# A change to a kernel

A Trainium2 kernel in raw Bass. Each change is traced through the code before it is run; then its result is given, and at the end why.

## The inputs

From the reference program:

~~~python
kernel_name = 'mk_vit_tower_d1_tok_img2048_r4_cd74d9'
~~~

The reference program's inputs, by name, type and shape:

~~~text
x: float32 [16, 256, 64, 2]
L0_tok_log_dt: float32 [256]
L0_tok_B_ri: float32 [256, 64, 2]
L0_tok_inv_A_real: float32 [256, 64]
L0_tok_A_imag: float32 [256, 64]
L0_attn_w_qkv: float32 [512, 1536]
L0_attn_b_qkv: float32 [1536]
L0_attn_pool_q: float32 [4, 512]
L0_attn_w_lm_qkv: float32 [512, 1536]
L0_attn_b_lm_qkv: float32 [1536]
L0_attn_w_lm_out: float32 [512, 512]
L0_attn_b_lm_out: float32 [512]
L0_attn_w_l2t_q: float32 [512, 512]
L0_attn_b_l2t_q: float32 [512]
L0_attn_w_l2t_out: float32 [512, 512]
L0_attn_b_l2t_out: float32 [512]
L0_attn_w_lm_kv: float32 [512, 1024]
L0_attn_b_lm_kv: float32 [1024]
L0_attn_w_out: float32 [512, 512]
L0_attn_b_out: float32 [512]
L0_attn_w_gate: float32 [512, 32]
L0_attn_b_gate: float32 [32]
L0_ffn_w_gate: float32 [2048, 512]
L0_ffn_w_up: float32 [2048, 512]
L0_ffn_w_down: float32 [512, 2048]
~~~

## The kernel

This version passes the check below. Parts that the changes do not touch are left out, as marked.

~~~python
import math
from contextlib import ExitStack, contextmanager
import concourse.bass as bass
import numpy as np
from concourse import mybir
ALU = mybir.AluOpType
ACT = mybir.ActivationFunctionType
AX = mybir.AxisListType
F32 = mybir.dt.float32
BF16 = mybir.dt.bfloat16
FP8 = mybir.dt.float8e4
U32 = mybir.dt.uint32
P = 128
BATCH = 16
TOK = 256
D = 512
NST = 64
H = 32
DH = 16
M = 4
S = 64
NBLK = TOK // S
NL = NBLK * M
ROWS = BATCH * NL
I = 2048
KC = D // P
# ... lines 27 to 29 left out
SCALE = DH ** -0.5
# ... lines 31 to 69 left out
    def __init__(self, eng, sem, per=0, turn=None):
        self.eng, self.sem, self.per, self.turn, self.n = eng, sem, per, turn, 0
# ... lines 72 to 82 left out
    def __init__(self, sem, per=1):
        self.sem, self.per = sem, per
# ... lines 85 to 90 left out
def tokenizer(nc, A, K, consts_d, h_d):
    CH = 16
    CS = 13
    NCH = TOK // CH
    ctx = ExitStack()
    with ctx:
        def sb(name, shape, dt=F32):
            return ctx.enter_context(nc.sbuf_tensor(name, shape, dt))
        def sem(name):
            return nc.alloc_semaphore(name)
# ... lines 101 to 112 left out
        W = sb("tk_w", [P, 2, TOK, 8])
# ... lines 114 to 118 left out
        R, hs = (W[:, k].rearrange("p t b -> p (t b)").rearrange("p (u t a) -> p u t a", u=2, t=CH)
                 for k in range(2))
        ps = [ctx.enter_context(nc.psum_tensor(f"tk_ps{i}", [P, 512], F32)) for i in range(8)]
# ... lines 122 to 153 left out
        block = ctx.enter_context(nc.Block())
        @block.sync
        def _(sp):
            sp.dma_start(cst[:], consts_d).then_inc(s_ld, 16)
            sp.dma_start(ldt[:], A["L0_tok_log_dt"].rearrange("(a p) -> p a", p=P)).then_inc(s_ld, 16)
            sp.dma_start(iar[:], A["L0_tok_inv_A_real"].rearrange("(a p) n -> p a n", p=P)).then_inc(s_ld, 16)
            sp.dma_start(aim[:], A["L0_tok_A_imag"].rearrange("(a p) n -> p a n", p=P)).then_inc(s_ld, 16)
            sp.dma_start(bri[:], A["L0_tok_B_ri"].rearrange("(a p) n r -> p a n r", p=P)).then_inc(s_ld, 16)
# ... lines 162 to 165 left out
            sp.dma_start(K.bias_rows[:, 0:gate0], bias[0:gate0].partition_broadcast(P)).then_inc(K.s_bias, 16)
            sp.dma_start(K.bias_rows[:, gate0 + H:], bias[gate0:].partition_broadcast(P)).then_inc(K.s_bias, 16)
# ... lines 168 to 176 left out
        def _(act):
# ... lines 178 to 239 left out
        def _(dve):
# ... lines 241 to 345 left out
            for ch in range(NCH):
# ... lines 347 to 355 left out
                dve.tensor_tensor(L[:, u, 0, 0:CS], L[:, u, 0, 0:CS], L[:, u, 1, 0:CS], ALU.add).then_inc(l_ready, 1)
                dve.wait_ge(sin_ready, ch + 1)
                dve.wait_ge(s_er, ch // 2 + 1)
                dve.tensor_tensor(R[:, u], nf[:, u], ER[:, t0:t0 + CH], ALU.mult).then_inc(r_ready, 1)
# ... lines 360 to 362 left out
        def _(pe):
# ... lines 364 to 397 left out
class PoolAttention:
    def __init__(self, nc, ctx, name):
        def sb(n, shape, dt=F32):
            return ctx.enter_context(nc.sbuf_tensor(f"{name}_{n}", shape, dt))
        def count(n, per=1):
            return PerTile(nc.alloc_semaphore(f"{name}_{n}"), per)
# ... lines 404 to 409 left out
        self.zeroed = nc.alloc_semaphore(f"{name}_zeroed")
        self.scores = count("scores")
# ... lines 412 to 418 left out
        self.lm = count("lm")
# ... lines 420 to 425 left out
    def vector_max(self, dve, t, bank):
        dve.wait_ge(self.scores.sem, self.scores.upto(t))
# ... lines 428 to 440 left out
    def tensor_transpose(self, pe, t, bank, ident):
        pe.wait_ge(self.prob.sem, self.prob.upto(t))
        pe.transpose(bank[:, P:2 * P], self.pa[:].rearrange("p b s -> p (b s)"), ident).then_inc(self.ptp.sem, 1)
# ... lines 444 to 455 left out
    def vector_pick(self, dve, t, bank, headm, out):
        dve.wait_ge(self.sums.sem, self.sums.upto(t))
        dve.wait_ge(self.lm.sem, self.lm.done(t, 1))
# ... lines 459 to 464 left out
        ins.then_inc(self.lm.sem, 1)
def attention_local(nc, A, K, h_s, q_s, k_s, v_s, o_s):
    ctx = ExitStack()
    with ctx:
        def sb(name, shape, dt=F32):
            return ctx.enter_context(nc.sbuf_tensor("al_" + name, shape, dt))
        def sem(name):
            return nc.alloc_semaphore("al_" + name)
# ... lines 473 to 479 left out
        bias_rows = K.bias_rows
# ... lines 481 to 491 left out
        xn = sb("xn", [P, 2, D])
# ... lines 493 to 512 left out
        ps = ctx.enter_context(nc.psum_tensor("al_ps", [P, 8, 512], F32))
        s_w = sem("s_w")
# ... lines 515 to 531 left out
        s_bits = sem("bits")
# ... lines 533 to 552 left out
        block = ctx.enter_context(nc.Block())
        @block.sync
        def _(sp):
            for q in (*hx_in, *v_out, *qk_out, *o_out):
                q.credit(sp)
            for T in range(2):
                sp.dma_start(hx[:, T], h_s[T * P:(T + 1) * P, 0]).then_inc(hx_in[T].sem, 16)
            wv = A["L0_attn_w_qkv"].rearrange("(c p) n -> p c n", p=P)
            sp.dma_start(w[:, :, 2 * D:gate0], wv[:, :, 2 * D:gate0]).then_inc(s_w, 16)
            sp.dma_start(w[:, :, gate0 + H:], wv[:, :, gate0:]).then_inc(s_w, 16)
            sp.dma_start(w[:, :, gate0:gate0 + H], A["L0_attn_w_gate"].rearrange("(c p) n -> p c n", p=P)
                         ).then_inc(s_w, 16)
# ... lines 565 to 574 left out
            def weights(n):
                sp.wait_ge(wv_r.sem, wv_r.done(n, 1))
                for u, x in enumerate(weight_sources(n)):
                    sp.dma_start(qwt[:, u], x).then_inc(wq_in.sem, 16)
            weights(0)
            for n in (1, 2):
                for T in range(2):
                    sp.wait_ge(xn_r.sem, xn_r.upto((n - 1) * 2 + T))
                    sp.dma_start(hx[:, T], h_s[T * P:(T + 1) * P, n]).then_inc(hx_in[T].sem, 16)
            def element(i, last=False):
                for T in range(2):
                    t = i * 2 + T
                    row = lambda x: x[bass.ds(t, 1)].rearrange("a p d -> (a p) d")
                    if last and T == 1:
                        sp.wait_ge(q_p.sem, q_p.upto(t))
                        bias = A["L0_attn_b_lm_qkv"]
                        sp.dma_start(K.weights(0, 3 * D), A["L0_attn_w_lm_qkv"].rearrange("(c p) n -> p c n", p=P)
                                     ).then_inc(K.s_lm, 16)
                        sp.dma_start(K.lm_b[:, 0:2 * KC], bias[0:2 * D].rearrange("(c p) -> p c", p=P)
                                     ).then_inc(K.s_lm, 16)
                        sp.dma_start(K.lm_b[:, 2 * KC:], bias[2 * D:].partition_broadcast(P)).then_inc(K.s_lm, 16)
# ... lines 596 to 600 left out
                    sp.dma_start(row(q_s), qT[:, T].rearrange("p c t -> p (c t)")).then_inc(qk_out[T].sem, 16)
# ... lines 602 to 610 left out
                    sp.dma_start(row(o_s), o[:, T]).then_inc(o_out[T].sem, 16)
# ... lines 612 to 624 left out
        def _(pool):
# ... lines 626 to 629 left out
            def rope_sums(t):
                for part, ready, free, out in ((1, kr_r, kT_p, ks_r), (0, qr_r, qT_p, qs_r)):
# ... lines 632 to 634 left out
                    pool.tensor_tensor(qk[:, part * D:(part + 1) * D].rearrange("p (h d) -> p h d", d=DH), r1[:, heads],
                                       r2[:, heads], ALU.add).then_inc(out.sem, 1)
# ... lines 637 to 669 left out
        def _(act):
# ... lines 671 to 675 left out
            def turned(t, T):
# ... lines 677 to 682 left out
            def values(t, i, T):
                act.wait_ge(vg_a.sem, vg_a.upto(t))
                act.wait_ge(v_out[T].sem, v_out[T].done(i, 1))
                act.activation(v[:, T, 0:half], ps[:, 2, 0:half], ACT.Copy)
                act.wait_ge(qr_r.sem, qr_r.done(t, 1))
                act.activation(tg[:], ps[:, 2, half:half + H], ACT.Tanh, scale=0.5).then_inc(tg_r.sem, 1)
                act.wait_ge(vg_b.sem, vg_b.upto(t))
                act.activation(v[:, T, half:], ps[:, 3, 0:half], ACT.Copy).then_inc(vs_r.sem, 1)
# ... lines 691 to 698 left out
            def key_bias():
                act.activation(ps[:, 5], bias_rows[:, D:2 * D], ACT.Copy).then_inc(bk_r.sem, 1)
            def query_bias():
                act.activation(ps[:, 4], bias_rows[:, 0:D], ACT.Copy).then_inc(bq_r.sem, 1)
            def value_bias():
                act.activation(ps[:, 2, 0:half + H], bias_rows[:, 2 * D:gate0 + H], ACT.Copy)
                act.activation(ps[:, 3, 0:half], bias_rows[:, gate0 + H:], ACT.Copy).then_inc(bv_r.sem, 1)
            act.wait_ge(s_bits, 1)
# ... lines 707 to 773 left out
        def _(dve):
# ... lines 775 to 803 left out
            def gates(t, i, T):
                dve.wait_ge(tg_r.sem, tg_r.upto(t))
                dve.wait_ge(o_out[T].sem, o_out[T].done(i, 1))
                dve.tensor_scalar(omg[:, T], tg[:], -0.5, 0.5, ALU.mult, ALU.add)
                dve.tensor_scalar(o[:, T, D:], tg[:], 0.5, 0.5, ALU.mult, ALU.add)
# ... lines 809 to 833 left out
            dve.tensor_scalar(pqs[:], pqs[:], SCALE, None, ALU.mult).then_inc(s_set, 1)
# ... lines 835 to 892 left out
        def _(pe):
# ... lines 894 to 908 left out
            def values(t, T):
                pe.wait_ge(xT_r.sem, xT_r.upto(t))
                pe.wait_ge(bv_r.sem, bv_r.upto(t))
                project(ps[:, 2, 0:half + H], T, slice(2 * D, gate0 + H)).then_inc(vg_a.sem, 1)
                project(ps[:, 3, 0:half], T, slice(gate0 + H, 3 * D + H)).then_inc(vg_b.sem, 1)
            for bank in (2, 3, 5, 4):
                ins = pe.matmul(ps[:, bank], K.identb[:], caus[:].rearrange("p h s -> p (h s)"), start=True, stop=True)
            ins.then_inc(s_bits, 1)
# ... lines 917 to 919 left out
            pe.wait_ge(s_w, 16 * 3)
# ... lines 921 to 927 left out
            def element(i, last=False):
                for T in range(2):
# ... lines 930 to 946 left out
                    ins.then_inc(att.scores.sem, 1)
# ... lines 948 to 955 left out
                    for k in range(KC):
                        for b in range(2):
                            for g in range(4):
                                rows = slice(32 * g, 32 * g + 32)
# ... lines 960 to 993 left out
def landmark_attention(nc, A, K, k_s, v_s):
    ctx = ExitStack()
    with ctx:
        def sb(name, shape, dt=F32):
            return ctx.enter_context(nc.sbuf_tensor("la_" + name, shape, dt))
        def sem(name):
            return nc.alloc_semaphore("la_" + name)
        c = K.c
        ident = c("ident")
        w, wo, wq = K.weights(0, 3 * D), sb("wo", [P, KC, D]), sb("wq", [P, KC, D])
        bqk, bv = K.lm_b[:, 0:2 * KC], K.lm_b[:, 2 * KC:]
        bo, bq = sb("bo", [P, KC]), sb("bq", [P, KC])
# ... lines 1006 to 1016 left out
        ps = ctx.enter_context(nc.psum_tensor("la_ps", [P, 8, 512], F32))
        s_w, s_w2 = K.s_lm, sem("w2_in")
        s_set, s_qk_p, s_qk, s_kbd, s_v_p, s_v = (sem(n) for n in ("set", "qkp", "qkc", "kbdc", "vp", "vc"))
        s_s, s_mx, s_sub, s_exp, s_pt, s_pta, s_pv, s_rd, s_lo = (sem(n) for n in (
            "s", "mxc", "sub", "exp", "pt", "pta", "pv", "rd", "loc"))
        s_lot, s_lotc, s_op, s_lm, s_qp, s_q = (sem(n) for n in ("lot", "lotc", "op", "lm", "qp", "qc"))
        block = ctx.enter_context(nc.Block())
        @block.sync
        def _(sp):
            sp.dma_start(wo[:], A["L0_attn_w_lm_out"].rearrange("(c p) n -> p c n", p=P)).then_inc(s_w2, 16)
            sp.dma_start(bo[:], A["L0_attn_b_lm_out"].rearrange("(c p) -> p c", p=P)).then_inc(s_w2, 16)
            sp.dma_start(wq[:], A["L0_attn_w_l2t_q"].rearrange("(c p) n -> p c n", p=P)).then_inc(s_w2, 16)
            sp.dma_start(bq[:], A["L0_attn_b_l2t_q"].rearrange("(c p) -> p c", p=P)).then_inc(s_w2, 16)
            for i in range(2):
                sp.dma_start(K.lt_k[:, i].rearrange("p t c d -> p t (c d)"),
                             k_s[2 * i:2 * i + 2].rearrange("a p d -> p a d")).then_inc(K.s_lt[i], 16)
                sp.dma_start(K.lt_v[:, i], v_s[2 * i:2 * i + 2].rearrange("a p d -> p a d")).then_inc(K.s_lt[2 + i], 16)
            sp.wait_ge(s_v_p, 2)
            bias = A["L0_attn_b_lm_kv"]
            sp.dma_start(K.weights(0, D), A["L0_attn_w_l2t_out"].rearrange("(c p) n -> p c n", p=P)
                         ).then_inc(K.s_lk, 16)
            sp.dma_start(K.weights(D, 2 * D), A["L0_attn_w_lm_kv"].rearrange("(c p) n -> p c n", p=P)
                         ).then_inc(K.s_lk, 16)
            sp.dma_start(K.lk_b[:, 0:KC], A["L0_attn_b_l2t_out"].rearrange("(c p) -> p c", p=P)).then_inc(K.s_lk, 16)
            sp.dma_start(K.lk_b[:, KC:2 * KC], bias[0:D].rearrange("(c p) -> p c", p=P)).then_inc(K.s_lk, 16)
            sp.dma_start(K.lk_b[:, 2 * KC:], bias[D:].partition_broadcast(P)).then_inc(K.s_lk, 16)
        @block.scalar
        def _(act):
            act.wait_ge(s_w, 48)
            for m in range(2 * KC):
                act.wait_ge(s_qk_p, m + 1)
                act.activation(qkT[:, m], ps[:, m, 0:ROWS], ACT.Identity, bias=bqk[:, m:m + 1]).then_inc(s_qk, 1)
            def exp(n):
                for g in range(4):
                    act.wait_ge(s_sub, 4 * n + g + 1)
                    act.activation(p[:, n % 2, g], p[:, n % 2, g], ACT.Exp).then_inc(s_exp, 1)
            exp(0)
            for n in range(4):
                for g in range(4):
                    act.wait_ge(s_pt, 4 * n + g + 1)
                    act.activation(pT[:, n % 2, g], ps[:, 4 * (n % 2) + g], ACT.Copy).then_inc(s_pta, 1)
                if n < 3:
                    exp(n + 1)
            for R in range(2):
                act.wait_ge(s_lot, R + 1)
                act.activation(loT[:, :, R * P:(R + 1) * P], ps[:, R].rearrange("p (c t) -> p c t", c=KC), ACT.Copy
                               ).then_inc(s_lotc, 1)
        @block.vector
        def _(dve):
            dve.tensor_scalar(kpar[:], c("par"), SCALE, None, ALU.mult).then_inc(s_set, 1)
# ... lines 1067 to 1075 left out
            dve.wait_ge(s_w, 48)
            for R in range(2):
                dve.wait_ge(s_v_p, R + 1)
                dve.tensor_tensor(v[:, R, :, 0:DH], ps[:, R].rearrange("p (h d) -> p h d", d=DH),
                                  bv[:].rearrange("p (h d) -> p h d", d=DH), ALU.add).then_inc(s_v, 1)
# ... lines 1081 to 1093 left out
            def outputs(n):
                R, hf, u = n // 2, n % 2, n % 2
# ... lines 1096 to 1111 left out
            for m in range(KC):
                dve.wait_ge(s_op, m + 1)
                dve.scalar_tensor_tensor(K.lmfT[:, m], ps[:, 4 + m, 0:ROWS], bo[:, m:m + 1], K.lmfT[:, m],
                                         ALU.add, ALU.add).then_inc(s_lm, 1)
            for m in range(KC):
                dve.wait_ge(s_qp, m + 1)
                dve.tensor_scalar(K.l2qT[:, :, m], ps[:, m, 0:ROWS].rearrange("p (i r) -> p i r", r=NL), bq[:, m:m + 1],
                                  SCALE, ALU.add, ALU.mult).then_inc(s_q, 1)
        @block.tensor
        def _(pe):
            pe.wait_ge(s_w, 48)
# ... lines 1123 to 1127 left out
            for R in range(2):
                pe.wait_ge(s_qk, R + 1)
# ... lines 1130 to 1135 left out
            pe.wait_ge(s_v, 2)
            def scores(n):
                R, hf, u = n // 2, n % 2, n % 2
                if n >= 2:
                    pe.wait_ge(s_lo, n - 1)
                for g in range(4):
                    pe.matmul(ps[:, 4 * u + g], K.identb[:], mask[:].rearrange("p a k -> p (a k)"), start=True,
                              stop=False, skip_group_check=True)
                for j in range(2):
                    for g in range(4):
                        rows = slice(32 * g, 32 * g + 32)
                        cc = 2 * hf + j
                        ins = pe.matmul(ps[:, 4 * u + g, j * 256:(j + 1) * 256], qkT[rows, cc, R * P:(R + 1) * P],
                                        kbd[rows, cc, R].rearrange("p r k -> p (r k)"), start=False, stop=True,
                                        skip_group_check=True)
                ins.then_inc(s_s, 1)
# ... lines 1152 to 1155 left out
            for n in range(4):
                R, hf, u = n // 2, n % 2, n % 2
# ... lines 1158 to 1181 left out
            for m in range(KC):
# ... lines 1183 to 1185 left out
                ins.then_inc(s_op, 1)
            pe.wait_ge(s_lm, KC)
# ... lines 1188 to 1192 left out
def landmarks_from_tokens(nc, K, k_s, v_s):
    ctx = ExitStack()
    with ctx:
        def sb(name, shape, dt=F32):
            return ctx.enter_context(nc.sbuf_tensor("lt_" + name, shape, dt))
        def sem(name):
            return nc.alloc_semaphore("lt_" + name)
# ... lines 1200 to 1208 left out
        ps = ctx.enter_context(nc.psum_tensor("lt_ps", [P, 7, 512], F32))
# ... lines 1210 to 1212 left out
        s_k, s_v = K.s_lt[0:2], K.s_lt[2:4]
        s_zero, s_ql, s_sc, s_max, s_exp, s_rec, s_norm, s_tr, s_copy, s_sum, s_lmx, s_pick, s_still = (sem(n) for n in (
            "zero", "ql", "sc", "max", "exp", "rec", "norm", "tr", "copy", "sums", "lmxr", "pick", "still"))
        block = ctx.enter_context(nc.Block())
        @block.sync
        def _(sp):
            for i in range(2, BATCH):
                u = i % 2
                sp.wait_ge(s_sc, i - 1)
                sp.dma_start(kT[:, u].rearrange("p t c d -> p t (c d)"),
                             k_s[2 * i:2 * i + 2].rearrange("a p d -> p a d")).then_inc(s_k[u], 16)
                sp.wait_ge(s_sum, i - 1)
                sp.dma_start(v[:, u], v_s[2 * i:2 * i + 2].rearrange("a p d -> p a d")).then_inc(s_v[u], 16)
        @block.gpsimd
        def _(pool):
            pool.memset(still[:], 0.0).then_inc(s_still, 1)
            pool.memset(pT[:], 0.0).then_inc(s_zero, 1)
        @block.scalar
        def _(act):
# ... lines 1232 to 1257 left out
        def _(dve):
# ... lines 1259 to 1305 left out
        def _(pe):
            def scores(i):
                u = i % 2
                pe.wait_ge(s_k[u], 16 * (i // 2 + 1))
                pe.wait_ge(s_ql, i + 1)
                if i >= 2:
                    pe.wait_ge(s_exp, i - 1)
                for y in range(Y):
                    T, b = y // 2, y % 2
                    for k in range(KC):
                        ins = pe.matmul(scores_b(u)[32 * k:32 * k + 32, y * S:(y + 1) * S],
                                        ql[:, u, k, y], kT[:, u, T, k, b * S:(b + 1) * S],
                                        start=True, stop=True)
                ins.then_inc(s_sc, 1)
# ... lines 1320 to 1328 left out
            def sums(i):
                u = i % 2
                pe.wait_ge(s_v[u], 16 * (i // 2 + 1))
# ... lines 1332 to 1340 left out
            def stream():
                for _ in range(2):
                    pe.matmul(ps[:, 6], K.identb[:], still[:], start=True, stop=True)
            pe.wait_ge(s_still, 1)
            for _ in range(4):
                stream()
            scores(0)
            for i in range(BATCH):
                transposes(i)
                stream()
                if i + 1 < BATCH:
# ... lines 1352 to 1409 stand in the diff
    st(eng.tensor_reduce(ebits.bitcast(F32), x, AX.X, ALU.max, apply_absolute_value=True))
    st(eng.tensor_scalar(ebits, ebits, EXP_MASK, None, ALU.bitwise_and))
    st(eng.tensor_scalar(ebits, ebits, float(lo), float(hi), ALU.max, ALU.min))
    st.mark(eng.tensor_scalar(inv.bitcast(U32), ebits, -1.0, float((254 + inv_offset) << 23), ALU.mult, ALU.add))
    st(eng.tensor_scalar(back, ebits.bitcast(F32), 2.0 ** back_offset, None, ALU.mult))
RSQRT_SEED = 0x5F3759DF
def rsqrt_steps(dve, st, var, ve, y, t):
    st(dve.tensor_scalar(ve, var, EPS_LN, None, ALU.add))
    st(dve.tensor_scalar(t.bitcast(U32), ve.bitcast(U32), 1, None, ALU.logical_shift_right))
    st(dve.tensor_scalar(y.bitcast(U32), t.bitcast(U32), -1.0, float(RSQRT_SEED), ALU.mult, ALU.add))
    for _ in range(3):
        st(dve.tensor_tensor(t, y, y, ALU.mult))
        st(dve.scalar_tensor_tensor(t, t, -0.5, ve, ALU.mult, ALU.mult))
        st(dve.scalar_tensor_tensor(y, t, 1.5, y, ALU.add, ALU.mult))
def attention_global(nc, A, K, ctx, ps, h_s, q_s, o_s, gv_s, h1_s):
    def sb(name, shape, dt=F32):
        return ctx.enter_context(nc.sbuf_tensor("ag_" + name, shape, dt))
    def sem(name):
        return nc.alloc_semaphore("ag_" + name)
# ... lines 1429 to 1435 stand in the diff
    qT, gate, o, h = sb("qT", [P, 2, 2, KC, P]), sb("gate", [P, 2, 2, H]), sb("o", [P, 2, 2, D]), sb("h", [P, 2, 2, D])
    floor = sb("floor", [P, 2 * H])
    mx, sm, sg = sb("mx", [P, 2 * H]), sb("sm", [P, 2 * H]), sb("sg", [P, 2 * H])
    p, pT = sb("p", [P, 2, D]), sb("pT", [P, 2, KC, P])
# ... lines 1440 to 1443 left out
    xn, xv = sb("xn", [P, 2, D]), sb("xv", [P, 2, D])
# ... lines 1445 to 1447 left out
    s_w, s_b, s_set, s_d, s_pl, s_bits, bias_r = (sem(n) for n in ("w_in", "b_in", "set", "d", "pl", "bits", "bias"))
    q_in, o_in, h_in, g_in, gv_in = ([sem(f"{n}{u}") for u in range(2)] for n in (
        "q_in", "o_in", "h_in", "g_in", "gv_in"))
    h1_out = sem("h1_out")
    mask_r, eb_r = sem("mask"), sem("eb_r")
    gbk_r, gbd_r, s_p, sub_r, exp_r, sg_r, pt_p, pt_r, pv_p, a2_r, a_r, at_p, at_r = (sem(n) for n in (
# ... lines 1454 to 1460 stand in the diff
        return x[2 * i:2 * i + 2].rearrange("a p d -> p a d")
    def sync(sp):
        def queries(i):
            if i >= 2:
# ... lines 1465 to 1470 stand in the diff
                sp.dma_start(gvr[r * NL:(r + 1) * NL, i % 2], gv_s[i * NL:(i + 1) * NL]).then_inc(gv_in[i % 2], 16)
        def gates(i):
            if i >= 2:
                sp.wait_ge(sg_r, i - 1)
            sp.dma_start(gate[:, i % 2], rows_of(o_s, i)[:, :, D:]).then_inc(g_in[i % 2], 16)
        def local(i):
            if i >= 2:
                sp.wait_ge(a_r, i - 1)
            sp.dma_start(o[:, i % 2], rows_of(o_s, i)[:, :, 0:D]).then_inc(o_in[i % 2], 16)
        def residual(i):
            if i >= 2:
                sp.wait_ge(h1_t, 2 * i - 2)
            sp.dma_start(h[:, i % 2], h_s[:, i].rearrange("(b p) d -> p b d", p=P)).then_inc(h_in[i % 2], 16)
        def store(i):
            sp.wait_ge(h1_t, 2 * i + 2)
            sp.dma_start(rows_of(h1_s, i), h1[:]).then_inc(h1_out, 16)
        def quantized(i):
            sp.wait_ge(xq_r, i + 1)
            for T in range(2):
# ... lines 1490 to 1504 stand in the diff
            if 2 <= j + 3 < BATCH:
                local(j + 3)
            if some(j - 2):
                quantized(j - 2)
            if 2 <= j + 4 < BATCH:
                gates(j + 4)
            if some(j):
                store(j)
            if 2 <= j + 2 < BATCH:
                residual(j + 2)
            if 2 <= j + 5 < BATCH:
                queries(j + 5)
            if 2 <= j + 5 < BATCH:
                values(j + 5)
        quantized(BATCH - 2)
        return quantized
    def gpsimd(pool):
        def scaled(i):
            pool.wait_ge(ex_r, i + 1)
            pool.tensor_tensor(xv[:].rearrange("p t (k s) -> p (t k) s", s=QB),
                               xn[:].rearrange("p t (k s) -> p (t k) s", s=QB),
                               inv[:, :, None].to_broadcast([P, 32, QB]), ALU.mult).then_inc(xv_r, 1)
        def gated_sum(i):
# ... lines 1528 to 1531 left out
            pool.tensor_tensor(a[:], a2[:], o[:, i % 2], ALU.add).then_inc(a_r, 1)
        ps_ = Steps(pool, s_pl)
        def deviations(i):
            pool.wait_ge(mv_r, i + 1)
            for _ in range(3):
                ps_(pool.tensor_tensor(t1[:], y[:], y[:], ALU.mult))
                ps_(pool.tensor_tensor(t1[:], t1[:], ve[:], ALU.mult))
                ps_(pool.tensor_scalar(t1[:], t1[:], -0.5, 1.5, ALU.mult, ALU.add))
# ... lines 1540 to 1554 left out
            if some(j - 1):
                scaled(j - 1)
            if some(j):
                deviations(j)
        quantized(BATCH - 2)
# ... lines 1560 to 1566 stand in the diff
                                     scale=c("headm")[:, n:n + 1])
            ins.then_inc(gbk_r, 1)
        def values(i):
            act.wait_ge(gv_in[i % 2], 128 * (i // 2 + 1))
            if i:
                act.wait_ge(pv_p, i)
            rows = gvr[:, i % 2].rearrange("p (c h d) -> p c h d", c=KC, h=8)
            for n in range(8):
                ins = act.activation(gvbd[:, :, n], rows[:, :, n], ACT.Copy, scale=c("headm")[:, n:n + 1])
            ins.then_inc(gbd_r, 1)
# ... lines 1577 to 1584 left out
        def rows(i):
# ... lines 1586 to 1589 left out
        def normalised(i):
# ... lines 1591 to 1593 left out
            for T in range(2):
                ins = act.activation(xn[:, T], h1[:, T], ACT.Identity, bias=nmr[:, T:T + 1], scale=y[:, T:T + 1])
            ins.then_inc(xn_r, 1)
        def bias(i, T):
            if i:
# ... lines 1599 to 1604 stand in the diff
        def masked(i):
            if i:
                act.wait_ge(sub_r, i)
            for T in range(2):
# ... lines 1609 to 1617 stand in the diff
                rows(j + 1)
            if some(j + 2):
                probs(j + 2)
            if some(j + 1):
                bias(j + 1, 0)
# ... lines 1623 to 1629 left out
            if some(j + 4):
                keys(j + 4)
            if 0 < j + 3 < BATCH:
                values(j + 3)
        return normalised
    def vector(dve):
# ... lines 1636 to 1639 left out
        def softmax(i):
            dve.wait_ge(s_p, i + 1)
            s3 = ps[:, 0:2].rearrange("p b (h l) -> p (b h) l", l=NL)
            ls(dve.tensor_reduce(mx[:], s3, AX.X, ALU.max))
            ls(dve.tensor_tensor(mx[:].rearrange("p (b h) -> p b h", b=2), mx[:].rearrange(
                "p (b h) -> p b h", b=2), c("rvalid")[:, :, None].to_broadcast([P, 2, H]), ALU.mult))
            if i:
                dve.wait_ge(pt_p, i)
            dve.tensor_tensor(p[:].rearrange("p b (h l) -> p (b h) l", l=NL), s3,
                              mx[:, :, None].to_broadcast([P, 2 * H, NL]), ALU.subtract).then_inc(sub_r, 1)
# ... lines 1650 to 1659 left out
        def gated(i):
# ... lines 1661 to 1664 left out
            dve.tensor_tensor(a2[:].rearrange("p b (h d) -> p (b h) d", d=DH),
                              ps[:, 4:6].rearrange("p b (h d) -> p (b h) d", d=DH),
                              sg[:, :, None].to_broadcast([P, 2 * H, DH]), ALU.mult).then_inc(a2_r, 1)
        def residual(i, T):
            dve.wait_ge(op_p, 2 * i + T + 1)
            if T == 0:
                dve.wait_ge(h_in[i % 2], 16 * (i // 2 + 1))
                if i:
                    dve.wait_ge(h1_out, 16 * i)
                    dve.wait_ge(xn_r, i)
            dve.tensor_tensor(h1[:, T], ps[:, op_bank[T]], h[:, i % 2, T], ALU.add).then_inc(h1_t, 1)
            dve.wait_ge(h1_t, 2 * i + T + 1)
            ls.mark(dve.bn_stats(bn[:, T], h1[:, T]))
        def statistics(i):
# ... lines 1679 to 1684 left out
            ls(dve.tensor_scalar(ve[:], mv[:, :, 1], EPS_LN, None, ALU.add))
            if i:
                dve.wait_ge(xn_r, i)
            dve.tensor_scalar(y[:].bitcast(U32), ve[:].bitcast(U32), -0.5, float(RSQRT_SEED), ALU.mult, ALU.add
                              ).then_inc(mv_r, 1)
        def block_maxima(i):
            dve.wait_ge(xn_r, i + 1)
            ls(dve.tensor_reduce(eb[:].bitcast(F32), blocks(xn[:]), AX.X, ALU.max, apply_absolute_value=True))
        def exponents(i):
# ... lines 1694 to 1699 left out
            dve.tensor_scalar(inv[:].bitcast(U32), eb[:], -1.0, float((254 - 4) << 23), ALU.mult, ALU.add
                              ).then_inc(ex_r, 1)
            dve.tensor_scalar(back[:], eb[:].bitcast(F32), 2.0 ** 4, None, ALU.mult).then_inc(eb_r, 1)
        def quantized(i):
            dve.wait_ge(xv_r, i + 1)
            if i:
                dve.wait_ge(xq_r, i)
# ... lines 1707 to 1713 stand in the diff
                sums(j + 2)
            if some(j - 1):
                block_maxima(j - 1)
            if some(j):
                residual(j, 0)
# ... lines 1719 to 1722 left out
            if some(j):
                residual(j, 1)
                statistics(j)
            if some(j - 1):
                quantized(j - 1)
            if some(j + 3):
# ... lines 1729 to 1737 stand in the diff
                if i == 0:
                    pe.wait_ge(s_w, 16)
            pe.wait_ge(bias_r, 2 * i + T + 1)
            out = ps[:, op_bank[T]]
            for k in range(KC):
                ins = pe.matmul(out, aT[:, T, k], w[:, k], start=False, stop=True, skip_group_check=True)
            ins.then_inc(op_p, 1)
        def turned(src, bank, out):
            for T in range(2):
                for k in range(KC):
                    ins = pe.matmul(ps[:, bank + T, k * P:(k + 1) * P], src[:, T, k * P:(k + 1) * P], ident,
                                    start=(k == 0), stop=True, is_transpose=True, skip_group_check=True)
            ins.then_inc(out, 1)
        def rows(i):
            pe.wait_ge(a_r, i + 1)
            turned(a, 4, at_p)
        def probs(i):
# ... lines 1755 to 1759 left out
            turned(p, 2, pt_p)
        def scores(i):
            pe.wait_ge(q_in[i % 2], 16 * (i // 2 + 1))
            pe.wait_ge(gbk_r, i + 1)
            pe.wait_ge(mask_r, i + 1)
            for T in range(2):
                for k in range(KC):
                    ins = pe.matmul(ps[:, T, k * P:(k + 1) * P], qT[:, i % 2, T, k],
                                    gkbd[:, k].rearrange("p h l -> p (h l)"), start=False, stop=True,
                                    skip_group_check=True)
            ins.then_inc(s_p, 1)
        def sums(i):
            pe.wait_ge(pt_r, i + 1)
            pe.wait_ge(gbd_r, i + 1)
            if i:
                pe.wait_ge(at_r, i)
            for T in range(2):
                for k in range(KC):
# ... lines 1778 to 1784 stand in the diff
            if some(j + 1):
                rows(j + 1)
            if some(j + 2):
                probs(j + 2)
            if some(j + 3):
                scores(j + 3)
# ... lines 1791 to 1793 left out
def ffn(nc, K, ctx, ps, attended, h1_s, out):
    def sb(name, shape, dt=F32):
        return ctx.enter_context(nc.sbuf_tensor("ff_" + name, shape, dt))
    def count(name, per=1):
        return PerTile(nc.alloc_semaphore("ff_" + name), per)
# ... lines 1799 to 1813 left out
    s_d, s_bits = nc.alloc_semaphore("ff_d"), nc.alloc_semaphore("ff_bits")
    s_tick, s_tickp = (nc.alloc_semaphore(f"ff_tick{k}") for k in range(2))
    NU = 4
    def sync(sp, tail):
        for q in (*h1_in, *y_out, *zt_in):
            q.credit(sp)
        def residual(t, T):
            sp.wait_ge(res_r.sem, res_r.done(t, 2))
            sp.wait_ge(attended.h1_out, 16 * (t // 2 + 1))
            sp.dma_start(h1[:, T], h1_s[bass.ds(t, 1)].rearrange("a p d -> (a p) d")).then_inc(h1_in[T].sem, 16)
# ... lines 1824 to 1853 left out
    def scalar(act, tail):
        for q in (sg_r, y_r, res_r):
            q.credit(act)
        act.wait_ge(s_bits, 1)
# ... lines 1858 to 1862 left out
        def residual(i, T):
            act.wait_ge(h1_in[T].sem, h1_in[T].upto(i))
            act.wait_ge(y_r.sem, y_r.done(i * 2 + T, 2))
            act.activation(acc[T], h1[:, T], ACT.Copy).then_inc(res_r.sem, 1)
# ... lines 1867 to 1924 left out
    def tensor(pe):
# ... lines 1926 to 1930 left out
        ins.then_inc(s_bits, 1)
# ... lines 1932 to 1938 left out
        def gates(q, t, hf):
            pe.wait_ge(sg_r.sem, sg_r.done(q, 1))
            if q % NU == 0:
                pe.wait_ge(attended.xt_in, 32 * (q // NU + 1))
            project(gate, K.wgT, g_p, t, hf)
# ... lines 1944 to 1967 left out
        for q in range(2):
            gates(q, 0, q)
# ... lines 1970 to 1976 left out
class Kept:
    def __init__(self, nc, ctx):
        self.cst = ctx.enter_context(nc.sbuf_tensor("cst", [P, NCONST], F32))
        self.identb = ctx.enter_context(nc.sbuf_tensor("identb", [P, P], BF16))
        self.eps = ctx.enter_context(nc.sbuf_tensor("eps", [P, 1], F32))
        self.bias_rows = ctx.enter_context(nc.sbuf_tensor("bias_rows", [P, 3 * D + H], F32))
        self.s_bias = nc.alloc_semaphore("bias_early")
        self.eps_ln = self.eps[:]
    def stages(self, nc, ctx):
        self.gkT = ctx.enter_context(nc.sbuf_tensor("gkT", [P, KC, ROWS], F32))
# ... lines 1987 to 1992 stand in the diff
        a, b = CAT[name]
        return self.cst[:, a:b]
# ... lines 1995 to 2007 stand in the diff
def phase(nc):
    before = nc.snapshot_sems()
    yield
    nc.clear_and_free_semaphores(nc.allocated_since(before))
    nc.all_engine_barrier()
# ... lines 2013 to 2016 left out
def attention_and_ffn(nc, A, K, h_s, q_s, o_s, gv_s, h1_s, out):
    last = BATCH - 1
    with ExitStack() as ctx:
        ps = ctx.enter_context(nc.psum_tensor("af_ps", [P, 8, 512], F32))
        attended = attention_global(nc, A, K, ctx, ps, h_s, q_s, o_s, gv_s, h1_s)
        sync, gpsimd, scalar, vector, tensor = ffn(nc, K, ctx, ps, attended, h1_s, out)
        block = ctx.enter_context(nc.Block())
        @block.sync
        def _(sp):
            quantized = attended.sync(sp)
            sync(sp, lambda j: quantized(last))
        @block.gpsimd
        def _(pool):
            scaled, quantized = attended.gpsimd(pool)
            gpsimd(pool, lambda j: (scaled, quantized)[j](last))
        @block.scalar
        def _(act):
            normalised = attended.scalar(act)
            scalar(act, lambda j: normalised(last))
        @block.vector
        def _(dve):
            block_maxima, exponents, quantized = attended.vector(dve)
            def tail(j):
                if j == 0:
                    block_maxima(last)
                    exponents(last)
                else:
                    quantized(last)
            vector(dve, tail)
        @block.tensor
        def _(pe):
            attended.tensor(pe)
            tensor(pe)
def build(nc, A, consts_d, out):
    def scratch(name, shape, dt=F32):
        return nc.dram_tensor(name, shape, dt, kind="Internal").ap()
    NT = 2 * BATCH
    h_s = scratch("h_s", (TOK, BATCH, D))
    q_s, k_s, v_s = (scratch(n, (NT, P, D)) for n in ("q_s", "k_s", "v_s"))
    o_s = scratch("o_s", (NT, P, D + H))
    with ExitStack() as ctx:
        ctx.enter_context(nc.allow_non_contiguous_dma(reason="a few thousand scalars of parameters"))
        K = Kept(nc, ctx)
        with phase(nc):
            tokenizer(nc, A, K, consts_d, h_s)
        K.stages(nc, ctx)
        gv_s = scratch("gv_s", (ROWS, D))
        with ExitStack() as landmarks:
            K.shared_weights(nc, landmarks)
            with phase(nc):
                attention_local(nc, A, K, h_s, q_s, k_s, v_s, o_s)
            K.early(nc, landmarks)
            with phase(nc):
# ... lines 2070 to 2081 stand in the diff
        'L0_attn_w_lm_kv', 'L0_attn_b_lm_kv', 'L0_attn_w_out', 'L0_attn_b_out', 'L0_attn_w_gate',
        'L0_attn_b_gate', 'L0_ffn_w_gate', 'L0_ffn_w_up', 'L0_ffn_w_down']
_OUTS = [((BATCH, TOK, D), 'float32')]
def kernel(**inputs):
    import numpy as _np
# ... lines 2087 to 2091 left out
    for name in _INS:
        a = _np.ascontiguousarray(inputs[name])
        arrays[f"in_{name}_dram"] = a
        args[name] = nc.dram_tensor(f"in_{name}_dram", a.shape, _mybir.dt.from_np(a.dtype), kind="ExternalInput").ap()
# ... lines 2096 to 2098 left out
    for i, (shape, dtype) in enumerate(_OUTS):
        dt = _mybir.dt.from_np(_np.dtype(dtype))
        outs.append(nc.dram_tensor(f"out_{i}_dram", shape, dt, kind="ExternalOutput").ap())
# ... lines 2102 to 2105 left out
~~~

## The check

Each version is built for the chip and then run in the instruction-level simulator with its race detector on. The run must end, and the outputs must be finite and agree with the reference within bounds. A version can fail by a data race, a semaphore race, a deadlock, NaN or inf, wrong values, a read of memory that it has not written, or a refusal by the build. The simulator fills memory that was never written with NaN and refuses most reads of bytes that still belong to an earlier tile.

## Change 1, to the kernel above

~~~diff
--- before.py
+++ after.py
@@ -1352,58 +1352,6 @@
                     scores(i + 1)
                 stream()
                 sums(i)
-def landmark_keys(nc, A, K, gv_s):
-    ctx = ExitStack()
-    with ctx:
-        def sb(name, shape, dt=F32):
-            return ctx.enter_context(nc.sbuf_tensor("lk_" + name, shape, dt))
-        def sem(name):
-            return nc.alloc_semaphore("lk_" + name)
-        wo, wkv = K.weights(0, D), K.weights(D, 2 * D)
-        bo, bk, bv = K.lk_b[:, 0:KC], K.lk_b[:, KC:2 * KC], K.lk_b[:, 2 * KC:]
-        gv = sb("gv", [P, 2, D])
-        ps = ctx.enter_context(nc.psum_tensor("lk_ps", [P, 8, 512], F32))
-        s_w = K.s_lk
-        s_op, s_lm, s_kp, s_vp, s_v, s_out = (sem(n) for n in ("op", "lm", "kp", "vp", "v", "out"))
-        block = ctx.enter_context(nc.Block())
-        @block.sync
-        def _(sp):
-            for R in range(2):
-                sp.wait_ge(s_v, R + 1)
-                sp.dma_start(gv_s[R * P:(R + 1) * P], gv[:, R]).then_inc(s_out, 16)
-            sp.wait_ge(s_out, 32)
-        @block.vector
-        def _(dve):
-            dve.wait_ge(s_w, 80)
-            for m in range(KC):
-                dve.wait_ge(s_op, m + 1)
-                dve.scalar_tensor_tensor(K.lmfT[:, m], ps[:, m, 0:ROWS], bo[:, m:m + 1], K.lmfT[:, m],
-                                         ALU.add, ALU.add).then_inc(s_lm, 1)
-            for m in range(KC):
-                dve.wait_ge(s_kp, m + 1)
-                dve.tensor_scalar(K.gkT[:, m], ps[:, 4 + m, 0:ROWS], bk[:, m:m + 1], SCALE, ALU.add, ALU.mult)
-            for R in range(2):
-                dve.wait_ge(s_vp, R + 1)
-                dve.tensor_tensor(gv[:, R], ps[:, R], bv, ALU.add).then_inc(s_v, 1)
-        @block.tensor
-        def _(pe):
-            pe.wait_ge(s_w, 80)
-            for m in range(KC):
-                for k in range(KC):
-                    ins = pe.matmul(ps[:, m, 0:ROWS], wo[:, k, m * P:(m + 1) * P], K.roT[:, k],
-                                    start=(k == 0), stop=(k == KC - 1))
-                ins.then_inc(s_op, 1)
-            pe.wait_ge(s_lm, KC)
-            for m in range(KC):
-                for k in range(KC):
-                    ins = pe.matmul(ps[:, 4 + m, 0:ROWS], wkv[:, k, m * P:(m + 1) * P], K.lmfT[:, k],
-                                    start=(k == 0), stop=(k == KC - 1))
-                ins.then_inc(s_kp, 1)
-            for R in range(2):
-                for k in range(KC):
-                    ins = pe.matmul(ps[:, R], K.lmfT[:, k, R * P:(R + 1) * P], wkv[:, k, D:],
-                                    start=(k == 0), stop=(k == KC - 1))
-                ins.then_inc(s_vp, 1)
 EXP_MASK = 0x7F800000
 def block_exponents(eng, st, x, ebits, inv, back, inv_offset, back_offset):
     lo, hi = 3 << 23, 249 << 23
@@ -1429,7 +1377,9 @@
     c = K.c
     ident = c("ident")
     w = sb("w", [P, KC, D])
-    b_rows = sb("b_rows", [P, D])
+    b_rows = K.bias_rows[:, 2 * D:3 * D]
+    wo, wkv = K.weights(0, D), K.weights(D, 2 * D)
+    bo, bk, bv = K.lk_b[:, 0:KC], K.lk_b[:, KC:2 * KC], K.lk_b[:, 2 * KC:]
     gvr = sb("gvr", [P, 2, D])
     gkbd = sb("gkbd", [P, KC, 8, NL])
     gvbd = sb("gvbd", [P, KC, 8, DH])
@@ -1454,7 +1404,10 @@
         "gbk", "gbd", "s", "sub", "exp", "sgr", "ptp", "ptr", "pv", "a2_r", "a_r", "atp", "atr"))
     op_p, h1_t, mv_r, nm_r, xn_r, ex_r, xv_r, x8_r, xq_r, xt_in = (sem(n) for n in (
         "op", "h1t", "mvr", "nmr_r", "xnr", "exr", "xvr", "x8r", "xqr", "xt_in"))
-    op_bank = (2, 6)
+    op_bank, gk_bank = (2, 6), (6, 7, 2, 3)
+    lko_p, lm_r, gk_p, gk_r, gv_p, gv_r = (sem(n) for n in ("lkop", "lmr", "gkp", "gkr", "gvp", "gvr_r"))
+    gv_out = [sem(f"gv_out{R}") for R in range(2)]
+    gv = xn
     def some(i):
         return 0 <= i < BATCH
     def rows_of(x, i):
@@ -1465,6 +1418,10 @@
                 sp.wait_ge(s_p, i - 1)
             sp.dma_start(qT[:, i % 2].rearrange("p b c t -> p b (c t)"), rows_of(q_s, i)).then_inc(q_in[i % 2], 16)
         def values(i):
+            if i == 0:
+                sp.wait_ge(gv_out[0], 16)
+            if i == 2:
+                sp.wait_ge(gv_out[1], 16)
             if i >= 2:
                 sp.wait_ge(gbd_r, i - 1)
             for r in range(8):
@@ -1490,15 +1447,19 @@
                 sp.dma_start_transpose(K.xqT[:, :, (i * 2 + T) * P:(i * 2 + T + 1) * P], xq[:, T]
                                        ).then_inc(xt_in, 16)
         queries(0)
-        values(0)
+        gates(0)
         queries(1)
-        gates(0)
         local(0)
         sp.dma_start(w[:], A["L0_attn_w_out"].rearrange("(c p) n -> p c n", p=P)).then_inc(s_w, 16)
         sp.dma_start(b_rows[:], A["L0_attn_b_out"].partition_broadcast(P)).then_inc(s_b, 16)
+        sp.wait_ge(gv_r, 1)
+        sp.dma_start(gv_s[0:P], gv[:, 0]).then_inc(gv_out[0], 16)
+        gates(1)
+        values(0)
+        residual(0)
         values(1)
-        residual(0)
-        gates(1)
+        sp.wait_ge(gv_r, 2)
+        sp.dma_start(gv_s[P:2 * P], gv[:, 1]).then_inc(gv_out[1], 16)
         local(1)
         residual(1)
         for j in range(-3, BATCH):
@@ -1560,7 +1521,9 @@
         return scaled, quantized
     def scalar(act):
         def keys(i):
-            if i:
+            if i == 0:
+                act.wait_ge(gk_r, KC)
+            else:
                 act.wait_ge(s_p, i)
             for n in range(8):
                 ins = act.activation(gkbd[:, :, n], K.gkT[:, :, i * NL:(i + 1) * NL], ACT.Copy,
@@ -1599,6 +1562,7 @@
                 act.wait_ge(h1_t, 2 * i - 1 + T)
             if i == T == 0:
                 act.wait_ge(s_b, 16)
+                act.wait_ge(s_bits, 2)
             if T == 0:
                 act.wait_ge(pt_r, min(i + 2, BATCH))
             act.activation(ps[:, op_bank[T]], b_rows[:], ACT.Copy).then_inc(bias_r, 1)
@@ -1609,9 +1573,9 @@
                 ins = act.activation(ps[:, T].rearrange("p (h l) -> p h l", l=NL),
                                      c("gmask")[:, None, T * NL:(T + 1) * NL].to_broadcast([P, H, NL]), ACT.Copy)
             ins.then_inc(mask_r, 1)
-        keys(0)
         act.wait_ge(s_bits, 1)
         masked(0)
+        keys(0)
         values(0)
         for j in range(-3, BATCH):
             if some(j + 1):
@@ -1707,7 +1671,22 @@
             dve.wait_ge(eb_r, i + 1)
             dve.tensor_scalar(x8[:], xv[:], 7.5 / 64, -7.5 / 64, ALU.min, ALU.max, saturate=False
                               ).then_inc(x8_r, 1)
-        for j in range(-3, BATCH):
+        def values_rows(R):
+            dve.wait_ge(gv_p, R + 1)
+            dve.tensor_tensor(gv[:, R], ps[:, 4 + R], bv, ALU.add).then_inc(gv_r, 1)
+        dve.wait_ge(K.s_lk, 80)
+        for m in range(KC):
+            dve.wait_ge(lko_p, m + 1)
+            dve.scalar_tensor_tensor(K.lmfT[:, m], ps[:, 4 + m, 0:ROWS], bo[:, m:m + 1], K.lmfT[:, m],
+                                     ALU.add, ALU.add).then_inc(lm_r, 1)
+        for m in range(KC):
+            dve.wait_ge(gk_p, m + 1)
+            dve.tensor_scalar(K.gkT[:, m], ps[:, gk_bank[m], 0:ROWS], bk[:, m:m + 1], SCALE, ALU.add, ALU.mult
+                              ).then_inc(gk_r, 1)
+        values_rows(0)
+        softmax(0)
+        values_rows(1)
+        for j in range(-2, BATCH):
             if some(j + 1):
                 gated(j + 1)
             if some(j + 2):
@@ -1729,9 +1708,35 @@
                 softmax(j + 3)
         return block_maxima, exponents, quantized
     def tensor(pe):
-        for bank in (0, 1, *op_bank):
-            ins = pe.matmul(ps[:, bank], K.identb[:], K.wdT[:, 0], start=True, stop=True)
-        ins.then_inc(s_bits, 1)
+        def bits(banks):
+            for bank in banks:
+                ins = pe.matmul(ps[:, bank], K.identb[:], K.wdT[:, 0], start=True, stop=True)
+            ins.then_inc(s_bits, 1)
+        def landmark_rows():
+            for m in range(KC):
+                for k in range(KC):
+                    ins = pe.matmul(ps[:, 4 + m, 0:ROWS], wo[:, k, m * P:(m + 1) * P], K.roT[:, k],
+                                    start=(k == 0), stop=(k == KC - 1))
+                ins.then_inc(lko_p, 1)
+        def landmark_keys():
+            pe.wait_ge(lm_r, KC)
+            for m in range(KC):
+                for k in range(KC):
+                    ins = pe.matmul(ps[:, gk_bank[m], 0:ROWS], wkv[:, k, m * P:(m + 1) * P], K.lmfT[:, k],
+                                    start=(k == 0), stop=(k == KC - 1))
+                ins.then_inc(gk_p, 1)
+        def landmark_values(R):
+            for k in range(KC):
+                ins = pe.matmul(ps[:, 4 + R], K.lmfT[:, k, R * P:(R + 1) * P], wkv[:, k, D:],
+                                start=(k == 0), stop=(k == KC - 1))
+            ins.then_inc(gv_p, 1)
+        bits((0, 1))
+        pe.wait_ge(K.s_lk, 80)
+        landmark_rows()
+        landmark_keys()
+        landmark_values(0)
+        pe.wait_ge(gk_r, KC)
+        bits(op_bank)
         def project(i, T):
             if T == 0:
                 pe.wait_ge(at_r, i + 1)
@@ -1778,7 +1783,9 @@
                     ins = pe.matmul(ps[:, 4 + T, k * P:(k + 1) * P], pT[:, T, k],
                                     gvbd[:, k].rearrange("p h d -> p (h d)"), start=True, stop=True)
             ins.then_inc(pv_p, 1)
-        for j in range(-3, BATCH):
+        scores(0)
+        landmark_values(1)
+        for j in range(-2, BATCH):
             if some(j):
                 project(j, 0)
                 project(j, 1)
@@ -1987,6 +1994,12 @@
         self.wgT = ctx.enter_context(nc.sbuf_tensor("wgT", [P, KC, I], BF16))
         self.wuT = ctx.enter_context(nc.sbuf_tensor("wuT", [P, KC, I], BF16))
         self.wdT = ctx.enter_context(nc.sbuf_tensor("wdT", [P, I // P, D], BF16))
+        rows = KC * ROWS
+        turned = ctx.enter_context(nc.sbuf_tensor("turned", [P, 2 * rows + KC * (3 * D + H)], F32))
+        self.xqT = turned[:, 0:KC * BATCH * P].bitcast(BF16).rearrange("p (c t) -> p c t", c=KC)
+        self.lmfT, self.roT = (turned[:, u * rows:(u + 1) * rows].rearrange("p (c r) -> p c r", c=KC) for u in range(2))
+        self.w = turned[:, 2 * rows:]
+        self.lk_b = ctx.enter_context(nc.sbuf_tensor("lk_b", [P, 2 * KC + D], F32))
         self.s_lm, self.s_lk, self.s_ag = (nc.alloc_semaphore(f"{n}_early") for n in ("lm", "lk", "ag"))
         self.s_lt = [nc.alloc_semaphore(f"lt_early{u}") for u in range(4)]
     def c(self, name):
@@ -1995,13 +2008,9 @@
     def weights(self, first, cols):
         return self.w[:, KC * first:KC * (first + cols)].rearrange("p (c n) -> p c n", c=KC)
     def shared_weights(self, nc, ctx):
-        self.lmfT = ctx.enter_context(nc.sbuf_tensor("lmfT", [P, KC, ROWS], F32))
         self.l2qT = ctx.enter_context(nc.sbuf_tensor("l2qT", [P, BATCH, KC, NL], F32))
-        self.roT = ctx.enter_context(nc.sbuf_tensor("roT", [P, KC, ROWS], F32))
-        self.w = ctx.enter_context(nc.sbuf_tensor("w", [P, KC * (3 * D + H)], F32))
         self.lm_b = ctx.enter_context(nc.sbuf_tensor("lm_b", [P, 2 * KC + D], F32))
     def early(self, nc, ctx):
-        self.lk_b = ctx.enter_context(nc.sbuf_tensor("lk_b", [P, 2 * KC + D], F32))
         self.lt_k = ctx.enter_context(nc.sbuf_tensor("lt_k", [P, 2, 2, KC, P], F32))
         self.lt_v = ctx.enter_context(nc.sbuf_tensor("lt_v", [P, 2, 2, D], F32))
 @contextmanager
@@ -2070,12 +2079,9 @@
                 landmark_attention(nc, A, K, k_s, v_s)
             with phase(nc):
                 landmarks_from_tokens(nc, K, k_s, v_s)
-            with phase(nc):
-                landmark_keys(nc, A, K, gv_s)
         h1_s = scratch("h1_s", (NT, P, D))
-        with nc.sbuf_tensor("xqT", [P, KC, NT * P], BF16) as K.xqT:
-            with phase(nc):
-                attention_and_ffn(nc, A, K, h_s, q_s, o_s, gv_s, h1_s, out)
+        with phase(nc):
+            attention_and_ffn(nc, A, K, h_s, q_s, o_s, gv_s, h1_s, out)
 _INS = ['x', 'L0_tok_log_dt', 'L0_tok_B_ri', 'L0_tok_inv_A_real', 'L0_tok_A_imag', 'L0_attn_w_qkv',
         'L0_attn_b_qkv', 'L0_attn_pool_q', 'L0_attn_w_lm_qkv', 'L0_attn_b_lm_qkv', 'L0_attn_w_lm_out',
         'L0_attn_b_lm_out', 'L0_attn_w_l2t_q', 'L0_attn_b_l2t_q', 'L0_attn_w_l2t_out', 'L0_attn_b_l2t_out',
~~~

### Trace

1. The diff in order.
 - `landmark_keys` and its phase are removed.
 - In `attention_global`, `b_rows` becomes a slice of `K.bias_rows`, and `wo`, `wkv`, `bo`, `bk`, `bv` are views of `K.weights` and `K.lk_b`.
 - New semaphores are `lko_p`, `lm_r`, `gk_p`, `gk_r`, `gv_p`, `gv_r` and `gv_out[0..1]`. `gv = xn`, and `gk_bank = (6, 7, 2, 3)`.
 - SP: `values(0)` and `values(2)` wait on `gv_out`; the prologue is reordered and has two stores to `gv_s`.
 - ACT: `keys(0)` waits `gk_r`, `bias(0, 0)` waits `s_bits` 2, and `masked(0)` precedes `keys(0)`.
 - DVE: landmark arithmetic, then `values_rows(0)`, `softmax(0)`, `values_rows(1)`, and a loop from -2.
 - PE: landmark matmuls in banks 4..7, 2, 3, then `scores(0)`, `landmark_values(1)`, and a loop from -2.
 - `Kept`: `turned` holds lmfT, roT and w, with `xqT` laid over them; `lk_b` moves to `stages`.

2. Shapes of `turned`. ROWS = 256, rows = 1024, w = 4 * 1568 = 6272, total 8320 fp32 = 33280 B. `xqT` takes 4 * 16 * 128 = 8192 fp32 = 16384 bf16, that is [4, 4096], which equals KC by NT*P. In the last phase the old 32768 B xqT and 2048 B b_rows give way to 33280 + 2080 B, a growth of 544 B. The local phase gains 2080 B for lk_b. Totals cannot be formed; the growth is small.

3. Does an xqT write meet a landmark read? The first write is SP `quantized(0)`, after `xq_r` 1. DVE makes that only after `residual(0, ...)`, which waits `op_p` from PE `project(0, ...)`, behind `landmark_values(1)`. The DVE lmfT accesses and the `bo` reads are earlier still. Matmuls complete in program order by the Trainium skill's TensorE page. Ordered.

4. `b_rows` occupies columns 1024:1536 of a 1568-column buffer. Its earlier readers are in `attention_local`, whose phase ends with an all-engine barrier. ACT reads it behind `s_b` 16. Closed.

5. Landmark matmuls. `landmark_rows` fills banks 4..7 with `lko_p` 1..4. DVE reads each and raises `lm_r` to 4. PE waits `lm_r` 4 and writes banks 6, 7, 2, 3; banks 6 and 7 have been read. `landmark_values(0)` writes bank 4, also read. `gk_r` 4 is awaited before `bits((2, 6))`, so DVE has finished with banks 2, 3, 6 and 7. All these chains start with `start=(k == 0)`. Bank 0 and 1 bits are set before `s_bits` 1, which ACT awaits before `masked(0)`; bank 6 bits precede `s_bits` 2, which `bias` awaits.

6. Could the prologue deadlock? PE stops at `scores(0)` for `q_in[0]` 16, `gbk_r` 1 and `mask_r` 1. `queries(0)` is issued first on SP. ACT does `masked(0)`, then `keys(0)` after `gk_r` 4, which DVE supplies without ACT. DVE does `values_rows(0)`, giving `gv_r` 1, and waits `s_p` 1. SP passes `gv_r` 1, stores, passes `gv_out[0]` 16 and issues `values(0)`, so ACT `values(0)` gets 8 * 16 = 128. `values_rows(1)` gets `gv_p` 2 from PE after `scores(0)`. SP then passes `gv_r` 2. No cycle.

7. `gv_s` in DRAM. Rows 0..127 serve i = 0..7 and need `gv_out[0]`; rows 128..255 serve i = 8..15, and `values(2)` awaits `gv_out[1]` before them in SP order. Every read is covered.

8. `gv` is `xn`. ACT `normalised(0)` overwrites it. Is the second store finished? `values(2)` on SP waits `gv_out[1]` 16, and ACT `values(2)` waits `gv_in[0]` 256 at the end of trip j = -1. `normalised(0)` needs h1, which needs project(0) at j = 0, so its place in the ACT stream is later. Covered. The first store is covered through ACT `values(0)`.

9. Banks 4 and 5 pass from the landmark values to the attention sums. `values_rows(R)` reads `ps[:, 4 + R]`, and PE `sums(i)` writes `ps[:, 4 + T, ...]`. For bank 4, `sums(0)` waits `gbd_r` 1; ACT raises it after `gv_in[0]` 128, SP issued those after `gv_out[0]`, and that store followed `gv_r` 1. The read of bank 4 is before the write.

10. What orders `values_rows(1)` reading bank 5 before `sums(0)` writing it? The visible waits of `sums(0)` are `pt_r` 1 and `gbd_r` 1; `at_r` applies only for i > 0. The `gbd_r` chain reaches only `gv_r` 1, because SP issues `values(0)` before `sp.wait_ge(gv_r, 2)`. The `pt_r` chain goes back through PE `probs(0)`, ACT's exponent and `sub_r` 1. DVE raises `sub_r` on the subtraction inside `softmax(0)`, which stands before `values_rows(1)`.

11. Other routes. `scores(1)`, if it precedes `sums(0)`, waits `q_in[1]` (issued in the prologue), `gbk_r` 2 (ACT after `s_p` 1) and `mask_r` 2 (ACT after `sub_r` 1). None contains the second add. `gv_r` is awaited only by SP, and `gv_r` 2 reaches other engines through what SP issues after that wait, such as `values(2)` behind `gv_out[1]`, whose consumers are later than image 0. The next DVE signal after the add would be from its own `sums(0)`, and no printed wait carries that into PE `sums(0)`. The five lines inside PE `probs` and the ACT exponent lines are left out; the printed lines supply no edge.

12. Consequence. After `sub_r` 1, DVE has a bank 5 read outstanding behind `gv_p` 2, while PE may go through `probs(0)` and on to `sums(0)`. In usual timing the read probably wins, because exponent, transposes and a copy lie between, but nothing printed orders the pair. The Trainium skill's PSUM page makes simultaneous access by two engines to one bank and quadrant a collision and asks for a semaphore guard by bank.

13. Weighing. Space, aliases, DRAM rows and the prologue waits hold. The open place is bank 5, DVE `values_rows(1)` against PE `sums(0)`. The forecast is a race report there, tempered by the omitted wait lines in `probs`.

Verdict before the run: it fails with a data race (chance of passing: 36 in 100).

### Result

The version failed with a data race.

~~~text
PsumBankConflict: PSUM bank conflict (core 0): PE WRITE(af_ps) and the earlier DVE READ(af_ps) both use PSUM bank 5, partitions 0-31, and nothing orders them: the earlier instruction is DVE instruction #1527 and engine PE is only synchronized with DVE instructions through #1526.
Prior Instruction I-15853 : DVE TensorTensor wait:S[ag_gvp]>=2 out=[dt.float32@ag_xn_set+512:[[1024, 128], [1, 512]]] in=[dt.float32@af_ps_set+2560:[[4096, 128], [1, 512]], dt.float32@lk_b_set+8:[[520, 128], [1, 512]]] op=AluOpType.add  update:S[ag_gvr_r]++1
Current Instruction I-17974 :  PE Matmult out=[dt.float32@af_ps_set+2560:[[4096, 128], [1, 128]]] in=[dt.float32@ag_gvbd_set:[[512, 128], [1, 128]], dt.float32@ag_pT_set+512:[[1024, 128], [1, 128]]] start_tensor_calc=True stop_tensor_calc=True tile_size=(128, 128) tile_position=(0, 0) 
~~~

## Trying a fix

Step 10 found this fault. The read is I-15853, `values_rows(1)`, DVE #1527, behind `ag_gvp` 2; the write is I-17974, in `sums(0)` with T = 1. PE is synchronized through #1526 only. PE must see `gv_r` 2 before that bank 5 write.

~~~diff
--- before.py
+++ after.py
@@ -1777,5 +1777,7 @@
             pe.wait_ge(pt_r, i + 1)
             pe.wait_ge(gbd_r, i + 1)
-            if i:
+            if i == 0:
+                pe.wait_ge(gv_r, 2)
+            else:
                 pe.wait_ge(at_r, i)
             for T in range(2):
~~~

`gv_r` reaches 2 only when the bank 5 add completes, so every `sums(0)` write follows it, bank 4 included. That add needs `gv_p` 2, raised by PE before its loop, and `softmax(0)` needs `s_p` 1, raised earlier still, so no cycle arises. `gv_r` has just two increments. Later images keep the `at_r` wait. The remaining risk is a second fault in the moved buffers or in omitted lines. Chance of passing: 87 in 100.

The patched version passed the check.

The run confirms that the bank 5 fault is closed and shows no further fault; the patched version was not run on a chip. The patch cures it, giving up only overlap of the second landmark add with `sums(0)`. "PE must see `gv_r` 2" is too strict: placing `values_rows(1)` before `softmax(0)` likely serves too, through `sub_r` and the left-out lines of `probs`.

## Why change 1 failed

A PSUM bank and quadrant may pass to another engine only behind a semaphore raised by the last access to it, or by a later compute instruction or drain on that access's engine, directly or through a chain of waits, or behind a barrier such as `nc.all_engine_barrier()`. The rule comes from the bank guard on the Trainium skill's PSUM page. In the old kernel the landmark add sat in its own phase, closed by `nc.all_engine_barrier()`.

On a chip the hazard is real: the Trainium skill's PSUM page says a TensorE write and a VectorE read on one bank and quadrant at once raise an error and can return wrong data. Whether the two overlap in time is not run; the intervening exponent, transposes and copy make it rare.

The trace in hindsight. Steps 10 and 11 decided it. Step 8 places ACT `values(2)` "at the end of trip j = -1", which is right, since `values(j + 3)` then has index 2. Step 10's `pt_r` chain and step 11's image-1 route rested partly on left-out lines in `probs` and the exponent code; the message settles that they hold no later edge. Step 9's closure of bank 4 is consistent with the message naming bank 5; the wait in the patched version covers both banks. Step 3 has one false sentence: it says DVE makes `xq_r` 1. The printed DVE `quantized` only waits on `xq_r` and raises `x8_r`; `xq_r` is raised elsewhere, likely in the omitted GpSimd `quantized`. Its conclusion does not suffer if that raise follows `x8_r`, which DVE raises after `residual(0, ...)`.

To carry over. When work from a separate phase is moved into a pipelined prologue, check for each shared PSUM bank that the next writer on another engine is ordered, directly or through a chain of waits, behind a semaphore raised by the last read or by a later compute instruction or drain on the reading engine. A semaphore raised by an instruction that stands before that read on the reading engine does not cover it.
